# A change to a kernel

A Trainium2 kernel in raw Bass. Each change is traced through the code before it is run; then its result is given, and at the end why.

## The inputs

From the reference program:

~~~python
kernel_name = 'mk_conv_attn_hybrid_d2_conv_nchw256_r2_53d833'
~~~

The reference program's inputs, by name, type and shape:

~~~text
x: float32 [4, 128, 32, 32]
L0_conv_theta_w: float32 [64, 128]
L0_conv_phi_w: float32 [64, 128]
L0_conv_proj_w: float32 [128, 128]
L1_attn_Wk: float32 [128, 128]
L1_attn_bk: float32 [128]
L1_attn_Wq: float32 [128, 128]
L1_attn_bq: float32 [128]
L1_attn_Wv: float32 [128, 128]
L1_attn_bv: float32 [128]
L1_ffn_Wg: float32 [128, 8]
L1_ffn_bg: float32 [8]
L1_ffn_W1: float32 [8, 128, 512]
L1_ffn_b1: float32 [8, 512]
L1_ffn_W2: float32 [8, 512, 128]
L1_ffn_b2: float32 [8, 128]
~~~

## The kernel

This version passes the check below. Parts that the changes do not touch are left out, as marked.

~~~python
import math
from contextlib import ExitStack
import concourse.bass as bass
from concourse import mybir
F32 = mybir.dt.float32
F16 = mybir.dt.float16
BF16 = mybir.dt.bfloat16
I32 = mybir.dt.int32
U32 = mybir.dt.uint32
ALU = mybir.AluOpType
ACT = mybir.ActivationFunctionType
AX = mybir.AxisListType
P = 128
B = 4
S = 1024
T = S // P
TT = B * T
PAIRS = T // 2
UNITS = 2 * B
# ... lines 20 to 23 left out
HALF = 512
VW = P + 1
# ... lines 26 to 28 left out
E = 8
HID = 512
HC = HID // P
TR = 2 * P
CAP = TT * P + TR
# ... lines 34 to 40 left out
ROW = 2 * P + 4
PADS = E + E
IN_BUFS = 8
Y_BUFS = 24
def build(nc, x, theta_w, phi_w, proj_w, Wk, bk, Wq, bq, Wv, bv, Wg, bg, W1, b1, W2, b2, out):
    ds = bass.ds
    with ExitStack() as ctx:
# ... lines 48 to 51 left out
        def sem(name):
            return ctx.enter_context(nc.semaphore(name))
        X = sb("X", [P, B, S], F32)
        X16 = sb("X16", [P, 2, S], F16)
        X16h, X16l = (X16[:, j] for j in range(2))
        TOK = sb("TOK", [P, TT, P], F32)
        ZZ = sb("ZZ", [P, TT, ROW], F16)
        ZN = ZZ[:, :, 2 * P:ROW].bitcast(I32)
        QK = sb("QK", [P, 3, 4, S], F16)
        QH, QL, KH, KL = (QK[:, :, j, :] for j in range(4))
        VH = sb("VH", [P, 4, T, VW], F16)
        VL = sb("VL", [P, 4, T, P], F16)
        EH = sb("EH", [P, 2, T, S], F16)
        EL = sb("EL", [P, 2, T, S], F16)
        E32 = sb("E32", [P, 2, S], F32)
        mx = sb("mx", [P, T], F32)
# ... lines 68 to 79 left out
        svec = sb("svec", [P, 2], F32)
# ... lines 81 to 104 left out
        picked = sb("picked", [P, E, T], F16)
        tri = sb("tri", [P, P], F16)
# ... lines 107 to 118 left out
        padid = sb("padid", [P, PADS, 2, 2], I32)
        zer = sb("zer", [P, 2, 2 * P], F16)
        EH0, EH1 = (EH[:, j].rearrange("p a b -> p (a b)") for j in range(2))
        EL0, EL1 = (EL[:, j].rearrange("p a b -> p (a b)") for j in range(2))
# ... lines 123 to 139 left out
        tabi = sb("tabi", [P, 2, FIRST + SECOND + REST], I32)
        padrow = sb("padrow", [P, E], I32)
        ones16f = sb("ones16f", [P, 2 * E], F32)
        W1H = sb("W1H", [P, E * HID], F16)
# ... lines 144 to 150 stand in the diff
        zT = EH0[:, IN_BUFS * 2 * ROW:IN_BUFS * 2 * ROW + 4 * TR].rearrange("p (b h r) -> p b h r", b=2, h=2)
        hh, hl = (EH1[:, at:at + 2 * HC * TR].rearrange("p (b r) -> p b r", b=2)
                  for at in (4 * TR, 4 * TR + 2 * HC * TR))
        y32 = [t.bitcast(F32)[:, TR * b:TR * (b + 1)].rearrange("p (q c) -> p q c", q=2)
               for t in (EL0, QK0[:, 8 * S:]) for b in range(t.shape[1] // (2 * TR))]
        yid = sb("yid", [P, Y_BUFS, 2], U32)
        VL0 = VL[:].rearrange("p a t c -> p (a t c)")
        half = EL1.shape[1] // 2
        yin = [t.bitcast(F32).rearrange("p (t s c) -> p t s c", t=T, s=2)
               for t in (EL1[:, 0:half], EL1[:, half:], VL0, EH0[:, half:])]
        zbuf = nc.dram_tensor("zbuf", [E * CAP + E * TR, ROW], F16, kind="Internal").ap()
        ybuf = nc.dram_tensor("ybuf", [2 * TT * P + PADS * TR, P], F32, kind="Internal").ap()
        SC = ps("SC", [P, 2, HALF])
        MX = ps("MX", [P, S])
        PV = ps("PV", [P, 2, HALF])
# ... lines 166 to 171 stand in the diff
        const_ready = sem("const_ready")
        zero_ready = sem("zero_ready")
        preset = sem("preset")
        vecs = sem("vecs")
        augmented = sem("augmented")
        aug_full = sem("aug_full")
# ... lines 178 to 183 stand in the diff
        w_hi = sem("w_hi")
        w_ready = sem("w_ready")
        x_hi = sem("x_hi")
        x_lo = sem("x_lo")
        mx_full = sem("mx_full")
        mx_free = sem("mx_free")
# ... lines 190 to 211 left out
        iotas = sem("iotas")
        tri_zero = sem("tri_zero")
        wexp_in = sem("wexp_in")
        wexp_scaled = sem("wexp_scaled")
        wexp_lo = sem("wexp_lo")
# ... lines 217 to 231 left out
        pad_static = sem("pad_static")
# ... lines 233 to 254 left out
        def slot(u):
            return (0, 2, 1)[u % 3]
# ... lines 257 to 289 left out
        def rows_half(h):
            return MX[:, h * HALF:(h + 1) * HALF].bitcast(F16)
        def rank_sums(c):
            return PR[:, 1, T * E:3 * T * E] if c < 2 else MX[:, HALF:HALF + 2 * E * T]
# ... lines 294 to 300 left out
        def second_half(g, p):
            if isinstance(g, int) and g == PAIRS * UNITS - 1:
                return g * 4 + p + 3
            return g * 4 + (p + 5)
        def late_pair(u, a, i):
            if isinstance(i, int) and i == 0:
# ... lines 307 to 310 left out
        def load_experts(engine, registers, j):
            n = len(registers)
            engine.load(registers, tabi[0:1, 1, ds(j, n)])
# ... lines 314 to 317 left out
        def _(sp):
# ... lines 319 to 321 left out
            for b in range(B):
                sp.dma_start(X[:, b, :], x[b]).then_inc(x_in[b], 16)
            for j, (w, bias) in enumerate(((Wq, bq), (Wk, bk), (Wv, bv))):
                sp.dma_start(W32[:, 2 + j, :], w).then_inc(b_in, 16)
# ... lines 326 to 365 stand in the diff
                sp.dma_start(rows_[:, :, 0:2 * P], zer[:]).then_inc(pad_done, 16)
                sp.dma_start(rows_[:, :, 2 * P:ROW], padid[:, e].bitcast(F16)).then_inc(pad_done, 16)
            def load_tile(j):
# ... lines 369 to 371 left out
                r = sp.value_load(tabi[0:1, 0, j:j + 1], min_val=0, max_val=(E * CAP + E * TR) // TR - 1)
                sp.dma_start(tin[:, b], zbuf[ds(r * TR, TR), :].rearrange("(q p) r -> p q r", q=2)) \
                    .then_inc(tin_full[b], 16)
            H = T // 2
            def load_outputs(k, first, n):
                y_rows = ybuf[2 * P * first:2 * P * (first + n), :].rearrange("(t p s) c -> p t s c", p=P, s=2)
                t = first % T
                sp.dma_start(yin[first // T][:, t:t + n], y_rows).then_inc(y_in[k], 16)
            def store(k):
                sp.wait_ge(o_ready, k + 1)
                c = slice(k % 2 * HALF, (k % 2 + 1) * HALF)
                sp.dma_start(out[k // 2][:, c], X[:, k // 2, c]).then_inc(out_done, 16)
# ... lines 384 to 388 left out
            sp.wait_ge(pad_static, 16 * 2 * E)
# ... lines 390 to 415 left out
        def _(pool):
# ... lines 417 to 423 left out
            iot(ZN[:, :, 0], [[2 * P, TT]], base=0, channel_multiplier=2).then_inc(iotas, 1)
            nc.gpsimd.memset(padid[:, :, :, 1], 2 * E).then_inc(iotas, 1)
            iot(padid[:, :, :, 0], [[TR, PADS], [P, 2]], base=2 * TT * P - 1, channel_multiplier=1) \
                .then_inc(iotas, 1)
            nc.gpsimd.memset(zer[:], 0.0).then_inc(iotas, 1)
            kw = dict(channel_multiplier=0, allow_small_or_imprecise_dtypes=True)
            iot(iota_e[:], [[1, E], [0, T]], base=0, **kw).then_inc(iotas, 1)
            iot(tile_ends[:], [[TR, MT]], base=0, **kw).then_inc(iotas, 1)
            iot(iotaj[:], [[1, REST]], base=0, **kw).then_inc(iotas, 1)
            iot(ecap[:], [[CAP, E]], base=0, **kw).then_inc(iotas, 1)
            iot(ecapt[:], [[CT, E]], base=0, **kw).then_inc(iotas, 1)
            iot(start[:], [[CAP, E]], base=0, **kw).then_inc(iotas, 1)
            nc.gpsimd.memset(restart[:], 1.0).then_inc(iotas, 1)
            nc.gpsimd.memset(ones16f[:], 1.0).then_inc(iotas, 1)
            nc.gpsimd.memset(tri[:], 1.0).then_inc(tri_zero, 1)
            pool.wait_ge(tri_zero, 1)
            pool.wait_ge(iotas, 12)
            nc.gpsimd.affine_select(out=tri[:], in_=tri[:], compare_op=ALU.is_gt, fill=0.0, base=0,
                                    pattern=[[1, P]], channel_multiplier=-1).then_inc(iotas, 1)
            nc.gpsimd.memset(restart[:, :, 0:1], 0.0).then_inc(iotas, 1)
# ... lines 444 to 450 left out
            pool.wait_ge(pick_zero, 1)
            for r in (0, 32):
                k = slice(r, r + E)
# ... lines 454 to 459 stand in the diff
                    nc.gpsimd.indirect_dma_start(
                        out=zbuf, out_offset=bass.IndirectOffsetOnAxis(ap=posi[:, q, t:t + 1], axis=0),
                        in_=ZZ[:, t, :], in_offset=None).then_inc(scattered[t // T], 16)
            IN_UNIT = 4
            for s in STEPS:
                u, a, _, _ = roles(s)
                before = pair_before(s)
                if s >= UNITS or (u is None and a is None and before is None):
                    continue
                def normalise(a_, i):
                    n = i + (PAIRS * a_ + 1)
                    t = ds(i * 2 + T * (a_ % B), 2)
                    k = ds(i * 2, 2)
                    def wide(r, first=0):
                        return r.unsqueeze(2).to_broadcast([P, 2, P - first])
                    pool.wait_ge(mv_ready, 2 * i + (T * a_ + 2))
                    nc.gpsimd.tensor_tensor(ZC[:], TOK[:, t, :], wide(mv[:, a_ % 2, k, 0]), ALU.subtract) \
# ... lines 477 to 481 left out
                def split_last(i):
                    pool.wait_ge(z_ready, i + 1)
                    t = T * (a % B) + 2 * i
                    nc.gpsimd.tensor_tensor(ZZ[:, t:t + 2, P + 1:2 * P], (Z, ZC)[i % 2][:, :, 1:P], ZZ[:, t:t + 2, 1:P],
                                            ALU.subtract).then_inc(z_split, 1)
                def split(a_, i):
                    pool.wait_ge(zh_ready, i + (PAIRS * a_ + 1))
                    t = ds(i * 2 + T * (a_ % B), 2)
                    nc.gpsimd.tensor_tensor(ZZ[:, t, P + 1:2 * P], Z[:, :, 1:P], ZZ[:, t, 1:P], ALU.subtract) \
                        .then_inc(z_split, 1)
                def e_low(w, i):
                    pool.wait_ge(sc_free, second_half(i + PAIRS * w, 1) + 2)
                    c = slice(HALF, S)
                    nc.gpsimd.tensor_tensor(EL[:, w % 2, ds(i * 2, 2), c], E32h[1], EH[:, w % 2, ds(i * 2, 2), c],
                                            ALU.subtract).then_inc(e32_free[1], 1)
                def pair(i, before):
                    if before is not None:
                        normalise(*before)
                        split(*before)
                    late = late_pair(u, a, i)
# ... lines 502 to 530 stand in the diff
                                pool.wait_ge(rows_ready, 1)
                                scatter(0, 2)
                            pair(i, (a, i - 1))
                        scatter(2, 2)
# ... lines 535 to 542 stand in the diff
                        scatter(IN_UNIT * (i + 1), IN_UNIT)
                        split_last(i)
            for b in range(1, B):
                pool.wait_ge(rows_ready, b + 1)
# ... lines 547 to 557 left out
        def _(pe):
            def mm(o, w, r, start, stop):
                return nc.tensor.matmul(o, w, r, start=start, stop=stop)
# ... lines 561 to 564 left out
            for s in STEPS:
                u, a, m, v = roles(s)
                n_mx = mx_pairs(s)
                def residual_stream():
                    pe.wait_ge(x_in[v], 16)
                    pe.wait_ge(mx_free, n_mx)
                    for t in range(T):
                        last = nc.tensor.transpose(MX[:, t * P:(t + 1) * P], X[:, v, t * P:(t + 1) * P], ident32[:])
                    last.then_inc(mx_full, 1)
# ... lines 574 to 576 left out
                def transposes(i):
                    bank, _ = product(v, "rows")
                    o_ = rows_product()
                    pe.wait_ge(pr_free[bank], used(v, "rows", i) + 1)
                    pe.wait_ge(z_split, i + (PAIRS * (v - B) + 2))
                    for h in range(2):
                        for q in range(2):
                            t = i * 2 + (T * (v % B) + q)
                            at = h * 256 + q * P
                            last = mm(o_[:, at:at + P], ZZ[:, ds(t, 1), h * P:(h + 1) * P], ident16[:], True, True)
                    last.then_inc(pr_full[bank], 1)
                def stream():
                    return (KH[:, slot(v)], KL[:, slot(v)]) if lay else (X16h, X16l)
                def values(i):
# ... lines 591 to 595 left out
                    for q in range(2):
                        c = i * 256 + q * P
                        o_ = o[:, q * P:(q + 1) * P]
                        mm(o_, xh[:, ds(c, P)], W16[:, lay, 2, 0, :], True, False)
                        mm(o_, xh[:, ds(c, P)], W16[:, lay, 2, 1, :], False, False)
                        last = mm(o_, xl[:, ds(c, P)], W16[:, lay, 2, 0, :], False, True)
                    last.then_inc(pr_full[bank], 1)
                def projected(name, i):
                    bank, o_ = product(v, name)
                    j = 0 if name == "queries" else 1
                    pe.wait_ge(pr_free[bank], used(v, name, i) + 1)
                    xh, xl = stream()
                    mm(o_, W16[:, lay, j, 0, :], xh[:, ds(i * 256, 256)], True, False)
                    mm(o_, W16[:, lay, j, 0, :], xl[:, ds(i * 256, 256)], False, False)
# ... lines 610 to 618 stand in the diff
                    w = slot(x)
                    n = i + PAIRS * x
                    kh = KH[:, w, ds(i * 256 + p * P, P)]
                    kl = KL[:, w, ds(i * 256 + p * P, P)]
                    if h == 0:
                        pe.wait_ge(sc_free, p + 1 if x == 0 and isinstance(i, int) and i == 0 else first_half(n, p))
                    else:
                        pe.wait_ge(sc_free, second_half(n, p))
                    c = slice(h * HALF, (h + 1) * HALF)
                    o_ = SC[:, p, :]
                    mm(o_, kh, QH[:, w, c], True, False)
                    if x >= B:
                        mm(o_, kh, QL[:, w, c], False, False)
                        last = mm(o_, kl, QH[:, w, c], False, True)
                    else:
                        last = mm(o_, kl, QL[:, w, c], False, True)
                    last.then_inc(sc_full, 1)
                def outputs(i, p):
                    pe.wait_ge(pv_free, i * 2 + (T * a + p + 1))
                    o_ = PV[:, p, 0:VW]
                    for j in range(T):
                        e = ds(i * 256 + p * P, P)
                        mm(o_, EH[:, a % 2, j, e], VH[:, a % 4, j, :], j == 0, False)
                        mm(o_[:, 0:P], EH[:, a % 2, j, e], VL[:, a % 4, j, :], False, False)
                        last = mm(o_, EL[:, a % 2, j, e], VH[:, a % 4, j, :], False, j == T - 1)
                    last.then_inc(pv_full, 1)
                def router(o_, c):
                    mm(o_, X16h[:, c], WG16[:, 0, :], True, False)
                    mm(o_, X16l[:, c], WG16[:, 0, :], False, False)
                    return mm(o_, X16h[:, c], WG16[:, 1, :], False, True)
                def logits(i):
                    bank, o_ = product(v, "logits")
# ... lines 651 to 654 left out
                    for t in range(2 * i, 2 * i + 2):
                        last = router(o_[:, t * E:(t + 1) * E], slice(t * P, (t + 1) * P))
                    if i == PAIRS - 1:
                        last.then_inc(pr_full[bank], 1)
                def rank(c):
# ... lines 660 to 662 left out
                    else:
                        pe.wait_ge(mx_free, n_mx + 3)
                    flat = picked[:].rearrange("p e t -> p (e t)")
                    mm(rank_sums(c)[:, 0:E * T], tri[:], flat, True, True)
                    mm(rank_sums(c)[:, E * T:], ones16[:, 0:P], flat, True, True).then_inc(rank_full, 1)
                def rows_whole():
                    for h in range(2):
                        if h == 0:
                            pe.wait_ge(mx_free, n_mx + 1)
                        elif s > UNITS:
                            pe.wait_ge(rank_read, B - 1)
                        for t in range(h * PAIRS, (h + 1) * PAIRS):
                            if t % 2 == 0:
                                pe.wait_ge(z_split, t // 2 + (PAIRS * (v - B) + 2))
                            for k in range(2):
                                at = k * HALF + t % PAIRS * P
                                last = nc.tensor.transpose(rows_half(h)[:, at:at + P],
                                                           ZZ[:, T * (v % B) + t, k * P:(k + 1) * P], ident16[:])
                        last.then_inc(mx_full, 1)
                def logits_whole():
                    if s > UNITS:
                        full, o_ = last_logits, MX[:, 0:T * E]
                    else:
                        bank, o_ = product(v, "logits")
# ... lines 687 to 689 left out
                    for h in range(2):
                        pe.wait_ge(mx_free, n_mx + h + 2)
                        for t in range(h * PAIRS, (h + 1) * PAIRS):
                            last = router(o_[:, t * E:(t + 1) * E], slice(t * P, (t + 1) * P))
                    last.then_inc(full, 1)
                if a is None and v is None or s == UNITS + 1:
                    continue
                if s == -1:
                    pe.wait_ge(preset, 5)
# ... lines 699 to 704 stand in the diff
                        scores(u, i, 0, 0)
                    if first and v is not None and v < B:
                        residual_stream()
                    if v is not None and B <= v < UNITS:
# ... lines 709 to 713 left out
                    if first and m is not None:
# ... lines 715 to 718 left out
                    if first and a is not None:
# ... lines 720 to 737 left out
                    if first and v is not None and v < B:
# ... lines 739 to 774 left out
                if s == 0:
                    pe.wait_ge(aug_copied, 1)
                    mm(GR[:, 2 * P:3 * P], WT32[:, 0, :], WT32[:, 1, :], True, True).then_inc(gram_full, 1)
                with pe.Fori(2, PAIRS) as i:
                    pair(i, False, rest=True)
            FT = [PR[:, h, :].bitcast(F16) for h in range(2)]
            def rows_T(j, b, n):
# ... lines 782 to 784 left out
                for h in range(2):
                    for q in range(2):
                        at = h * TR + q * P
                        last = nc.tensor.transpose(FT[b % 2][:, at:at + P], tin[:, b, q, h * P:(h + 1) * P], ident16[:])
                last.then_inc(zt_full, 1)
            def hidden(j, b, first):
                pe.wait_ge(zt_ready, j + 1)
                if not first:
                    pe.wait_ge(hl_ready, j - 1)
                e = expert(pe, tile_expert, b)
                for c in range(HC):
                    o_ = WIDE[b % 2][:, c * TR:(c + 1) * TR]
                    w = ds(e * HID + c * P, P)
                    mm(o_, W1H[:, w], zT[:, b % 2, 0, :], True, False)
                    mm(o_, W1H[:, w], zT[:, b % 2, 1, :], False, False)
                    last = mm(o_, W1L[:, w], zT[:, b % 2, 0, :], False, True)
                last.then_inc(h_full, 1)
            def output(j, b, first, carried_over=False):
                pe.wait_ge(hl_ready, j + 1)
                if not first:
                    pe.wait_ge(y_ready, j - 1)
                e = expert(pe, last_experts if carried_over else tile_expert, b % 2 if carried_over else b)
                both = [W2HL[:, ds(e * HC + c, 1), :, :] for c in range(HC)]
                mine = pick[:, ds(e, 1), :]
                for q in range(2):
                    o_ = MX[:, (b % 2) * HALF + q * TR:(b % 2) * HALF + (q + 1) * TR]
                    for c in range(HC):
                        k = slice(c * TR + q * P, c * TR + (q + 1) * P)
                        if c < HC - 1:
                            mm(o_, hh[:, b % 2, k], both[c], c == 0, False)
                            mm(o_[:, 0:P], hl[:, b % 2, k], both[c][:, :, 0, :], False, False)
                        else:
                            mm(o_[:, 0:P], hl[:, b % 2, k], both[c][:, :, 0, :], False, False)
                            mm(o_[:, 0:P], mine, B2[:], False, False)
                            last = mm(o_, hh[:, b % 2, k], both[c], False, True)
                last.then_inc(y_full, 1)
            pe.wait_ge(table_ready, 2)
            tile_expert = expert_registers(pe, "pe_expert", IN_BUFS)
            last_experts = expert_registers(pe, "pe_last_expert", 2)
            load_experts(pe, tile_expert, 0)
            pe.wait_ge(pr_free[0], uses_before(UNITS + 2, 0) + 1)
# ... lines 826 to 831 stand in the diff
            pe.wait_ge(rank_read, 2)
            rows_T(None, 1, 16)
            rows_T(2, 2, 16)
# ... lines 835 to 839 left out
            for j in range(2, R):
                hidden(j, j, False)
                if j == 2:
                    pe.wait_ge(last_logits_read, 1)
                    pe.wait_ge(wexp_lo, 2 * PAIRS)
# ... lines 845 to 872 left out
            for b in range(B):
                if b == 0:
                    pe.wait_ge(y_ready, NT)
                for t in range(T):
# ... lines 877 to 879 left out
                    last = nc.tensor.transpose(WIDE[b % 2][:, t * P:(t + 1) * P], TOK[:, T * b + t, :], ident32[:])
                    if t % PAIRS == PAIRS - 1:
                        last.then_inc(o_full, 1)
        @block.scalar
        def _(act):
            def cp(o, i_, scale=1.0):
                return nc.scalar.activation(o, i_, ACT.Copy, scale=scale)
            nc.scalar.preload_act_table_set("natural_log_exp_and_others")
            act.wait_ge(wt_full, 1)
            for j in range(2):
                for h in range(2):
                    cp(W16[:, 0, j, 0, CE * h:CE * h + CE], SC[:, 0, CE * j:CE * j + CE], WS)
            cp(W16[:, 0, 2, 0, :], SC[:, 0, P:2 * P], WS).then_inc(w_hi, 1)
            def later_weights():
                act.wait_ge(aug_full, 1)
                cp(WT32[:].rearrange("p a b -> p (a b)"), GR[:, 0:2 * P]).then_inc(aug_copied, 1)
                cp(W16[:, 1, 2, 0, :], W32[:, 4, :], WS)
                cp(WG16[:, 0, :], Wg32[:], WS).then_inc(w_hi, 1)
                act.wait_ge(b2_in, 32)
                act.wait_ge(b2_zeroed, 1)
                for r in (0, 32):
                    cp(B2[r:r + E, :], B232[r:r + E, :], WS).then_inc(b2_high, 1)
            def gram_high():
                act.wait_ge(gram_full, 1)
                cp(W16[:, 1, 0, 0, :], GR[:, 2 * P:3 * P], WS).then_inc(w_hi, 1)
            FT = [PR[:, h, 0:TR].bitcast(F16) for h in range(2)]
            def rows_T(j):
                act.wait_ge(zt_full, j + 1)
                cp(zT[:, j % 2].rearrange("p h r -> p (h r)"), FT[j % 2]).then_inc(zt_ready, 1)
            for s in STEPS:
                u, a, m, v = roles(s)
                n_mx = mx_pairs(s)
                def high_x():
                    if v > 0:
                        for h in range(3):
                            act.wait_ge(pr_full[h], uses_before(v, h))
                    act.wait_ge(x_in[v], 16)
                    cp(X16h[:], X[:, v, :]).then_inc(x_hi, 1)
# ... lines 918 to 929 stand in the diff
                    o = X16 if v >= UNITS else QK[:, slot(v), 2:4, :]
                    cp(o[:, :, ds(i * 256, 256)], rows_product().rearrange("p (h c) -> p h c", h=2)) \
                        .then_inc(pr_free[bank], 1)
                def values(i):
                    bank, product_ = product(v, "values")
                    act.wait_ge(pr_full[bank], used(v, "values", i) + 1)
                    cp(VH[:, v % 4, ds(i * 2, 2), 0:P], product_, 1 / WS).then_inc(pr_high[bank], 1)
                def projected(name, i):
                    bank, product_ = product(v, name)
                    act.wait_ge(pr_full[bank], used(v, name, i) + 1)
                    c = ds(i * 256, 256)
                    if name == "queries":
                        cp(QH[:, slot(v), c], product_, 1 / WS).then_inc(pr_high[bank], 1)
                    else:
                        cp(KH[0:CE, slot(v), c], product_[0:CE, :], 1 / WS)
                        cp(KL[CE:P, slot(v), c], product_[CE:P, :], 1 / WS).then_inc(pr_high[bank], 1)
                def exponentials(x, i, p, h):
                    g = i + PAIRS * x
                    sc = SCALE[0 if x < B else 1]
                    c = slice(h * HALF, (h + 1) * HALF)
                    if h == 0:
                        act.wait_ge(sc_full, p + 1 if x == 0 and isinstance(i, int) and i == 0 else first_half(g, p))
# ... lines 952 to 956 left out
                    nc.scalar.activation(EH[:, x % 2, ds(i * 2 + p, 1), c], SC[:, p, :], ACT.Exp, scale=sc) \
                        .then_inc(sc_free, 1)
                def rstds(a_, i):
                    k = i + (PAIRS * a_ + 1)
                    act.wait_ge(mv_ready, 2 * i + (T * a_ + 2))
                    nc.scalar.activation(lnv[:], mv[:, a_ % 2, ds(i * 2, 2), 1], ACT.Ln, bias=lnc[:, 0:1]) \
# ... lines 963 to 965 left out
                routed = v is not None and v >= UNITS and not whole(v)
                def pair(i, before, first=False):
                    late = late_pair(u, a, i)
# ... lines 969 to 976 stand in the diff
                        transposed(3 * i)
                    if u is not None:
                        exponentials(u, i, 1, 0)
                    if before is not None:
                        rstds(*before)
                    if late is not None:
                        exponentials(*late, 0, 1)
                    if routed and i == 0:
                        transposed(1)
                    if v is not None and v < UNITS:
                        values(i)
                    if late is not None:
                        exponentials(*late, 1, 1)
                    if routed and i == 0:
                        transposed(2)
                    if v is not None and v < UNITS:
# ... lines 993 to 999 stand in the diff
                    n = PAIRS * (a_ - UNITS + 2) + i
                    act.wait_ge(shifted, n + 1)
                    act.wait_ge(z_split, PAIRS * a_ + i + (1 if n == 0 else 0))
                    for q in range(2):
                        k = 2 * i + q
                        t = T * (a_ % B) + k
                        for o_ in ((Z, ZC)[n % 2][:, q, 1:P], ZZ[:, t, 1:P]):
                            last = nc.scalar.activation(o_, TOK[:, t, 1:P], ACT.Identity,
                                                        scale=rstd[:, a_ % 2, k:k + 1], bias=nmr[:, a_ % 2, k:k + 1])
                    last.then_inc(z_ready, 1)
                def turned():
                    for h in range(2):
                        act.wait_ge(mx_full, n_mx + h + 1)
                        c = slice(h * HALF, (h + 1) * HALF)
                        cp(X16[:, :, c], rows_half(h).rearrange("p (k c) -> p k c", k=2)).then_inc(mx_free, 1)
                def second_weights(i):
                    act.wait_ge(wexp_in, 16)
                    g = slice(i * T, (i + 1) * T)
                    cp(W2HL[:, g, 0, :], Xg[:, g, :], WS).then_inc(wexp_scaled, 1)
                if s == UNITS - 2:
                    pair(0, before, True)
                    for i in range(1, PAIRS):
                        pair(i, (a, i - 1))
# ... lines 1023 to 1025 left out
                    continue
                if s == UNITS - 1:
                    pair(0, before, True)
                    for i in range(1, PAIRS):
                        pair(i, (a, i - 1))
# ... lines 1031 to 1033 left out
                    continue
# ... lines 1035 to 1063 left out
            def gelu(j):
                b = j % 2
                act.wait_ge(h_full, j + 1)
                nc.scalar.activation(WIDE[b], WIDE[b], ACT.Gelu, scale=1 / WS).then_inc(h_ready, 1)
# ... lines 1068 to 1070 left out
                cp(hh[:, b, :], WIDE[b]).then_inc(hh_ready, 1)
# ... lines 1072 to 1078 left out
            for k in range(2 * B):
                act.wait_ge(o_full, k + 1)
                c = slice(k % 2 * HALF, (k % 2 + 1) * HALF)
                cp(X[:, k // 2, c], WIDE[k // 2 % 2][:, c]).then_inc(o_ready, 1)
        @block.vector
        def _(dve):
            nc.vector.memset(nvec[:], -1.0)
            nc.vector.memset(svec[:, 0:1], 1.0)
            nc.vector.memset(svec[:, 1:2], WS).then_inc(vecs, 1)
            nc.vector.memset(ones16[:], 1.0).then_inc(const_ready, 1)
            nc.vector.memset(B2[:], 0.0).then_inc(b2_zeroed, 1)
            dve.wait_ge(vecs, 1)
            nc.vector.memset(nvec[0:1, :], 0.0)
            nc.vector.memset(svec[0:1, 0:1], 1.0 / CST)
            nc.vector.memset(svec[0:1, 1:2], WS / CST).then_inc(vecs, 1)
# ... lines 1094 to 1096 left out
            nc.vector.memset(rec[:], 0.0).then_inc(mx_free, 1)
            nc.vector.memset(lnc[:, 0:1], EPS)
            nc.vector.memset(lnc[:, 1:2], math.log(RK)).then_inc(sc_free, 2)
            nc.vector.memset(lnv[:], 0.0).then_inc(e32_free[0], 1)
            nc.vector.memset(Z[:], 0.0).then_inc(e32_free[1], 1)
            nc.vector.memset(nt[:], 0.0).then_inc(pr_free[0], 1)
            nc.vector.memset(r0[:], 0.0).then_inc(pr_free[1], 1)
# ... lines 1104 to 1109 stand in the diff
                    w = W16[:, 0, j, :, CE * h:CE * h + CE]
                    nc.vector.scalar_tensor_tensor(out=w[:, 1, :], in0=SC[:, 0, CE * j:CE * j + CE], scalar=WS,
# ... lines 1112 to 1117 stand in the diff
                nc.vector.scalar_tensor_tensor(out=W32[:, 2:5, :], in0=W0b[:], scalar=nvec[:, 0:1],
                                               in1=W32[:, 2:5, :], op0=ALU.mult, op1=ALU.add)
                dve.wait_ge(g_in, 48)
                nc.vector.scalar_tensor_tensor(out=Wg32[:], in0=Wg0b[:], scalar=nvec[:, 0:1], in1=Wg32[:],
                                               op0=ALU.mult, op1=ALU.add).then_inc(vecs, 1)
                dve.wait_ge(vecs, 3)
                nc.vector.tensor_scalar(Wg32[:], Wg32[:], svec[:, 0:1], None, ALU.mult)
                nc.vector.tensor_scalar(W32[:, 2:5, :], W32[:, 2:5, :], svec[:, 0:1], None, ALU.mult) \
                    .then_inc(augmented, 1)
            def later_weights():
                dve.wait_ge(w_hi, 3)
                for o, i_ in ((W16[:, 1, 0, :, :], GR[:, 2 * P:3 * P]), (W16[:, 1, 2, :, :], W32[:, 4, :])):
                    nc.vector.scalar_tensor_tensor(out=o[:, 1, :], in0=i_, scalar=WS, in1=o[:, 0, :], op0=ALU.mult,
                                                   op1=ALU.subtract).then_inc(w_ready, 1)
                nc.vector.scalar_tensor_tensor(out=WG16[:, 1, :], in0=Wg32[:], scalar=WS, in1=WG16[:, 0, :],
                                               op0=ALU.mult, op1=ALU.subtract).then_inc(w_ready, 1)
                dve.wait_ge(b2_high, 2)
                r = slice(32, 32 + E)
                nc.vector.scalar_tensor_tensor(out=B2[r, :], in0=B232[r, :], scalar=WS, in1=B2[r, :], op0=ALU.mult,
                                               op1=ALU.subtract).then_inc(b2_ready, 1)
            dve.wait_ge(const_ready, 2)
            dve.wait_ge(iotas, 14)
# ... lines 1140 to 1145 left out
            def tops(c):
# ... lines 1147 to 1152 left out
                nc.vector.tensor_tensor(gap[:, c, :], top[:, :, 1], top[:, :, 0], ALU.subtract).then_inc(gap_ready, 1)
                link(nc.vector.memset(spare[:], 0.0))
                link(nc.vector.tensor_copy(topf[:], topi[:, :, 0:2].rearrange("p t s -> p s t")))
            def picks(c):
                nc.vector.tensor_copy(ZN[:, T * c:T * c + T, 1], topf[:, 0, :])
                for q in range(2):
                    last = nc.vector.tensor_tensor(hot[:, q], iota_e[:],
# ... lines 1160 to 1167 left out
            def place(c):
# ... lines 1169 to 1177 left out
                last = nc.vector.tensor_tensor(start[:], rank_base[:, :, T - 1],
                                               sums_[:, E * T:].rearrange("p (e t) -> p e t", e=E)[:, :, T - 1], ALU.add)
                last.then_inc(rank_read, 1)
                dve.wait_ge(rank_read, c + 1)
                for q in range(2):
                    last = nc.vector.tensor_tensor(mine[:, q], hot[:, q], rows[:], ALU.mult)
                link(last)
                for q in range(2):
                    last = nc.vector.reduce_sum(posf[:, q, :], mine[:, q].rearrange("p e t -> p t e"), AX.X)
                link(last)
                nc.vector.tensor_copy(posi[:, :, T * c:T * c + T], posf[:]).then_inc(rows_ready, 1)
            def counted_tiles(o, op, less):
                link(nc.vector.scalar_tensor_tensor(out=cnt[:], in0=start[:], scalar=float(less), in1=ecap[:],
                                                    op0=ALU.subtract, op1=ALU.subtract))
                link(nc.vector.tensor_tensor(over[:], cnt[:].unsqueeze(2).to_broadcast([P, E, MT]),
                                             tile_ends[:].unsqueeze(1).to_broadcast([P, E, MT]), op))
                link(nc.vector.reduce_sum(o, over[:], AX.X))
            def table(at, n, segs):
                j0 = slice(at, at + n)
# ... lines 1197 to 1199 left out
                link(nc.vector.tensor_tensor(skip[:, 0:segs], bases[:, 1:segs + 1], bases[:, 0:segs], ALU.subtract))
                link(nc.vector.tensor_tensor(skip[:, 0:segs], skip[:, 0:segs], tiles[:, 0:segs], ALU.subtract))
# ... lines 1202 to 1205 left out
                nc.vector.reduce_sum(tabf[:, 1, j0], past, AX.X)
                link(nc.vector.reduce_sum(tabf[:, 0, j0], jump, AX.X))
# ... lines 1208 to 1214 left out
            def full_tiles(at, n):
                link(nc.vector.tensor_tensor(bases[:, 0:E], ecapt[:], done[:], ALU.add))
                link(nc.vector.tensor_tensor(tiles[:, 0:E], takes[:], done[:], ALU.subtract))
                table(at, n, E)
                link(nc.vector.tensor_scalar(upto[:], ends[:, 0:E], float(n), None, ALU.min))
                nc.vector.tensor_tensor(takes[:, 1:E], upto[:, 1:E], upto[:, 0:E - 1], ALU.subtract)
                link(nc.vector.tensor_copy(takes[:, 0:1], upto[:, 0:1]))
                link(nc.vector.tensor_tensor(done[:], done[:], takes[:], ALU.add))
            def last_counts():
                link(nc.vector.tensor_tensor(bases[:, 0:E], ecapt[:], done[:], ALU.add))
                link(nc.vector.tensor_tensor(bases[:, E:2 * E], ecapt[:], touched[:], ALU.add))
                link(nc.vector.tensor_tensor(tiles[:, 0:E], touched[:], done[:], ALU.subtract))
                counted_tiles(takes[:], ALU.is_gt, 0)
                link(nc.vector.tensor_tensor(tiles[:, E:2 * E], takes[:], touched[:], ALU.subtract))
            for s in STEPS:
                u, a, m, v = roles(s)
                n_mx = mx_pairs(s)
# ... lines 1232 to 1237 stand in the diff
                    return nc.vector.scalar_tensor_tensor(out=o, in0=i_, scalar=scale, in1=hi, op0=ALU.mult,
                                                          op1=ALU.subtract)
                def values(i):
                    bank, product_ = product(v, "values")
                    dve.wait_ge(pr_high[bank], highs(v, "values", i) + 1)
                    low(VL[:, v % 4, ds(i * 2, 2), :], product_.rearrange("p (t c) -> p t c", c=P),
                        VH[:, v % 4, ds(i * 2, 2), 0:P]).then_inc(pr_free[bank], 1)
                def queries(i):
                    bank, product_ = product(v, "queries")
                    dve.wait_ge(pr_high[bank], highs(v, "queries", i) + 1)
                    c = ds(i * 256, 256)
                    r_ = slice(CE if v < B else 0, P)
                    low(QL[r_, slot(v), c], product_[r_, :], QH[r_, slot(v), c]).then_inc(pr_free[bank], 1)
                def keys(i):
                    bank, product_ = product(v, "keys")
                    dve.wait_ge(pr_high[bank], highs(v, "keys", i) + 1)
                    c = ds(i * 256, 256)
                    r_ = slice(CE, P)
                    low(KH[r_, slot(v), c], product_[r_, :], KL[r_, slot(v), c]).then_inc(pr_free[bank], 1)
# ... lines 1257 to 1263 stand in the diff
                        dve.wait_ge(row_in[h], 16 * PAIRS * m)
                    nc.vector.tensor_scalar(mx16[:, h, :], mx[:, PAIRS * h:PAIRS * (h + 1)],
                                            -1.0 / (TOP if m < B else CST), None, ALU.mult).then_inc(mx_scaled, 1)
# ... lines 1267 to 1270 left out
                def e_low(i):
                    g = i + PAIRS * u
                    dve.wait_ge(sc_free, (2 if g == 0 else first_half(g, 1)) + 2)
                    c = slice(0, HALF)
                    nc.vector.tensor_tensor(EL[:, u % 2, ds(i * 2, 2), c], E32h[0], EH[:, u % 2, ds(i * 2, 2), c],
                                            ALU.subtract).then_inc(e32_free[0], 1)
                def e_low_late(w, i):
                    dve.wait_ge(sc_free, second_half(i + PAIRS * w, 1) + 2)
                    c = slice(HALF, S)
                    nc.vector.tensor_tensor(EL[:, w % 2, 2 * i:2 * i + 2, c], E32h[1],
                                            EH[:, w % 2, 2 * i:2 * i + 2, c], ALU.subtract).then_inc(e32_free[1], 1)
# ... lines 1282 to 1285 left out
                def residual(i, p):
                    k = i * 2 + (T * a + p)
                    t = ds(i * 2 + (T * (a % B) + p), 1)
# ... lines 1289 to 1291 left out
                def statistics(i, p):
                    nc.vector.bn_stats(stats[:, p, :], TOK[:, ds(i * 2 + (T * (a % B) + p), 1), :]) \
# ... lines 1294 to 1314 left out
                def split(a_, i):
# ... lines 1316 to 1318 left out
                    nc.vector.tensor_tensor(ZZ[:, t:t + 2, P + 1:2 * P], (Z, ZC)[n % 2][:, :, 1:P], ZZ[:, t:t + 2, 1:P],
                                            ALU.subtract).then_inc(z_split, 1)
# ... lines 1321 to 1330 left out
                def second_weights(i):
                    dve.wait_ge(wexp_scaled, PAIRS + (i + 2) % PAIRS + 1)
                    g = slice(i * T, (i + 1) * T)
                    nc.vector.scalar_tensor_tensor(out=W2HL[:, g, 1, :], in0=Xg[:, g, :], scalar=WS,
                                                   in1=W2HL[:, g, 0, :], op0=ALU.mult, op1=ALU.subtract) \
                        .then_inc(wexp_lo, 1)
# ... lines 1337 to 1339 left out
                def pair(i, before):
# ... lines 1341 to 1441 left out
            def low_halves(j):
# ... lines 1443 to 1446 left out
                nc.vector.tensor_tensor(hl[:, b, :], WIDE[b], hh[:, b, :], ALU.subtract).then_inc(hl_ready, 1)
            def output(j):
# ... lines 1449 to 1456 left out
                nc.vector.reduce_sum(y32[b], sums, AX.X).then_inc(y_ready, 1)
# ... lines 1458 to 1519 left out
~~~

## The check

Each version is built for the chip and then run in the instruction-level simulator with its race detector on. The run must end, and the outputs must be finite and agree with the reference within bounds. A version can fail by a data race, a semaphore race, a deadlock, NaN or inf, wrong values, a read of memory that it has not written, or a refusal by the build. The simulator fills memory that was never written with NaN and refuses most reads of bytes that still belong to an earlier tile.

## Change 1, to the kernel above

~~~diff
--- before.py
+++ after.py
@@ -144,7 +144,8 @@
         W1L = sb("W1L", [P, E * HID], F16)
         QK0 = QK[:].rearrange("p a b c -> p (a b c)")
         W2HL = QK0[:, 0:8 * S].rearrange("p (g k d) -> p g k d", g=E * HC, k=2)
-        W10b = [t[:].bitcast(F32) for t in (W1H, W1L)]
+        W10b = [EH1[:, h * PAIRS * S:(h + 1) * PAIRS * S].bitcast(F32) for h in range(2)]
+        W1w = EL1.bitcast(F32)
         Xw = X[:].rearrange("p a b -> p (a b)")
         Xg = Xw.rearrange("p (g d) -> p g d", g=E * HC)
         tin = EH0[:, 0:IN_BUFS * 2 * ROW].rearrange("p (b q r) -> p b q r", q=2, r=ROW)
@@ -166,6 +167,7 @@
         PR = ps("PR", [P, 2, HALF])
         GR = PV[:, 1, 0:3 * P]
         WIDE = [t[:].rearrange("p b n -> p (b n)") for t in (SC, PV)]
+        first_maxima = (WIDE[0], MX[:])
         x_in = [sem(f"x_in{b}") for b in range(B)]
         w_in = sem("w_in")
         b_in = sem("b_in")
@@ -178,6 +180,7 @@
         aug_copied = sem("aug_copied")
         gram_full = sem("gram_full")
         w1_in = sem("w1_in")
+        w1_row_in = sem("w1_row_in")
         w1_zeroed = sem("w1_zeroed")
         w1_augmented = sem("w1_augmented")
         wt_full = sem("wt_full")
@@ -326,40 +329,40 @@
                 sp.dma_start(W0b[:, j, :], w[0, :].partition_broadcast(P)).then_inc(b_in, 16)
             sp.dma_start(Wg32[:], Wg).then_inc(g_in, 16)
             sp.dma_start(Wg0b[:], Wg[0, :].partition_broadcast(P)).then_inc(g_in, 16)
+            sp.dma_start(W1w.rearrange("p (e h) -> p e h", e=E), W1.rearrange("e d h -> d e h")).then_inc(w1_in, 16)
+            for e in range(E):
+                sp.dma_start(W10b[e // PAIRS][1:P, e % PAIRS * HID:(e % PAIRS + 1) * HID],
+                             W1[e, 0, :].partition_broadcast(P - 1)).then_inc(w1_row_in, 16)
             sp.wait_ge(b_in, 16 * 6)
             for j, bias in enumerate((bq, bk, bv)):
                 sp.dma_start(W32[0:1, 2 + j, :], bias).then_inc(b_in, 16)
             sp.wait_ge(g_in, 16 * 2)
             sp.dma_start(Wg32[0:1, :], bg).then_inc(g_in, 16)
-            for e in range(E):
-                sp.dma_start(W10b[e // PAIRS][:, e % PAIRS * HID:(e % PAIRS + 1) * HID],
-                             W1[e, 0, :].partition_broadcast(P)).then_inc(w1_in, 16)
-            sp.wait_ge(iotas, 7)
-            unused = zbuf[E * CAP:, :].rearrange("(n q p) r -> n p q r", q=2, p=P)
-            for n in range(E):
-                sp.dma_start(unused[n, :, :, 0:2 * P], zer[:]).then_inc(pad_static, 16)
-                sp.dma_start(unused[n, :, :, 2 * P:ROW], padid[:, E + n].bitcast(F16)).then_inc(pad_static, 16)
             for r in (0, 32):
                 sp.dma_start(B232[r:r + E, :], b2).then_inc(b2_in, 16)
+            sp.wait_ge(w1_in, 16)
+            sp.dma_start(W1w[0:1], b1).then_inc(w1_in, 16)
+            def unused_tiles():
+                sp.wait_ge(iotas, 7)
+                unused = zbuf[E * CAP:, :].rearrange("(n q p) r -> n p q r", q=2, p=P)
+                for n in range(E):
+                    sp.dma_start(unused[n, :, :, 0:2 * P], zer[:]).then_inc(pad_static, 16)
+                    sp.dma_start(unused[n, :, :, 2 * P:ROW], padid[:, E + n].bitcast(F16)).then_inc(pad_static, 16)
             def row(m, h):
                 sp.wait_ge(mx_scaled, 2 * m + h + 1)
                 for t in range(PAIRS):
                     c = h * HALF + t * P
                     sp.dma_start(QL[0:1, slot(m), c:c + P], mx16[:, h, t:t + 1]).then_inc(row_in[h], 16)
             for m in range(UNITS):
-                if m == UNITS - 1:
-                    sp.wait_ge(wexp_lo, PAIRS)
-                    sp.dma_start(Xw.rearrange("p (e c d) -> p e c d", e=E, c=HC),
-                                 W2.rearrange("e (c h) d -> h e c d", c=HC)).then_inc(wexp_in, 16)
                 row(m, 0)
                 if m == 2:
                     sp.wait_ge(x_lo, B)
                     sp.wait_ge(mx_full, mx_base(1) + 1)
-                    sp.dma_start(Xw.rearrange("p (e h) -> p e h", e=E), W1.rearrange("e d h -> d e h")).then_inc(w1_in, 16)
+                    sp.dma_start(Xw.rearrange("p (e c d) -> p e c d", e=E, c=HC),
+                                 W2.rearrange("e (c h) d -> h e c d", c=HC)).then_inc(wexp_in, 16)
                 row(m, 1)
-                if m == 2:
-                    sp.wait_ge(w1_in, 16 * (1 + E))
-                    sp.dma_start(Xw[0:1], b1).then_inc(w1_in, 16)
+                if m == 0:
+                    unused_tiles()
             def pad(e):
                 r = sp.value_load(padrow[0:1, e:e + 1], min_val=e * CAP, max_val=e * CAP + TT * P)
                 rows_ = zbuf[ds(r, TR), :].rearrange("(q p) r -> p q r", q=2)
@@ -454,6 +457,17 @@
                 nc.gpsimd.tensor_copy(pick[k], ident32[k, k].unsqueeze(2).to_broadcast([E, E, P])) \
                     .then_inc(picks_made, 1)
                 pool.wait_ge(picks_made, r // 32 + 1)
+            pool.wait_ge(w1_zeroed, 2)
+            pool.wait_ge(w1_row_in, 16 * E)
+            pool.wait_ge(w1_in, 32)
+            for i in range(PAIRS):
+                c = slice(i * S, (i + 1) * S)
+                nc.gpsimd.tensor_tensor(W1w[:, c], W1w[:, c], W10b[i // 2][:, i % 2 * S:(i % 2 + 1) * S],
+                                        ALU.subtract).then_inc(w1_augmented, 1)
+            for i in range(PAIRS):
+                pool.wait_ge(wexp_scaled, i + 1)
+                c = slice(i * S, (i + 1) * S)
+                nc.gpsimd.tensor_tensor(W1L[:, c], W1w[:, c], W1H[:, c], ALU.subtract).then_inc(wexp_lo, 1)
             def scatter(first, n):
                 for k in range(first, first + n):
                     t, q = divmod(k, 2)
@@ -502,29 +516,7 @@
                     if late is not None:
                         e_low(*late)
                 if s < UNITS - 1:
-                    def low_weights(i):
-                        pool.wait_ge(wexp_scaled, i + 1)
-                        c = ds(i * S, S)
-                        nc.gpsimd.tensor_tensor(W1L[:, c], Xw[:, c], W1H[:, c], ALU.subtract).then_inc(wexp_lo, 1)
-                    if s == 3:
-                        pool.wait_ge(w1_in, 16 * (2 + E))
-                        for t in W10b:
-                            nc.gpsimd.memset(t[0:1, :], 0.0).then_inc(w1_zeroed, 1)
-                        pool.wait_ge(w1_zeroed, 2)
-                    def expert_rows(i):
-                        c = slice(i * S, (i + 1) * S)
-                        nc.gpsimd.tensor_tensor(Xw[:, c], Xw[:, c], W10b[i // 2][:, i % 2 * S:(i % 2 + 1) * S],
-                                                ALU.subtract).then_inc(w1_augmented, 1)
                     pair(0, before)
-                    if s == 3:
-                        expert_rows(0)
-                    if s == 5:
-                        low_weights(0)
-                    if s == 3:
-                        for i in range(1, PAIRS):
-                            pair(i, (a, i - 1))
-                            expert_rows(i)
-                        continue
                     if s == UNITS - 2:
                         for i in range(1, PAIRS):
                             if i == PAIRS - 1:
@@ -535,8 +527,6 @@
                         continue
                     with pool.Fori(1, PAIRS) as i:
                         pair(i, None if a is None else (a, i - 1))
-                        if s == 5:
-                            low_weights(i)
                 else:
                     pair(0, before)
                     for i in range(PAIRS - 1):
@@ -610,9 +600,13 @@
                     last = mm(o_, W16[:, lay, j, 1, :], xh[:, ds(i * 256, 256)], False, True)
                     last.then_inc(pr_full[bank], 1)
                 def maxima(i, p):
-                    pe.wait_ge(mx_free, i * 2 + (n_mx + p + 1))
+                    if s == -1:
+                        pe.wait_ge(mx_free, i * 2 + (n_mx + p) if p else i * 2 + n_mx)
+                    else:
+                        pe.wait_ge(mx_free, i * 2 + (n_mx + p + 1))
+                    o_ = first_maxima[p] if s == -1 else MX
                     for h in range(2):
-                        last = mm(MX[:, h * HALF:(h + 1) * HALF], QH[:, slot(m), ds(i * 256 + p * P, P)],
+                        last = mm(o_[:, h * HALF:(h + 1) * HALF], QH[:, slot(m), ds(i * 256 + p * P, P)],
                                   KH[:, slot(m), h * HALF:(h + 1) * HALF], True, True)
                     last.then_inc(mx_full, 1)
                 def scores(x, i, p, h):
@@ -699,6 +693,8 @@
                 routed = v is not None and v >= UNITS and not whole(v)
                 def pair(i, first, second=False, rest=False):
                     late = late_pair(u, a, i)
+                    if first and u == 0:
+                        pe.wait_ge(mx_free, n_mx)
                     if first and u is not None:
                         pe.wait_ge(row_in[0], 16 * PAIRS * (u + 1))
                     if u is not None:
@@ -826,6 +822,7 @@
             rows_T(None, 0, 16)
             rows_whole()
             pe.wait_ge(sc_free, 2 + 4 * PAIRS * UNITS)
+            pe.wait_ge(wexp_lo, PAIRS)
             hidden(0, 0, True)
             logits_whole()
             pe.wait_ge(pr_free[1], uses_before(UNITS + B - 1, 1) + 1)
@@ -918,12 +915,13 @@
                 def residual_stream():
                     act.wait_ge(mx_full, n_mx)
                     cp(TOK[:, T * v:T * v + T, :], MX[:]).then_inc(mx_free, 1)
-                if s == 4:
-                    act.wait_ge(w1_augmented, PAIRS)
                 def first_weights(i):
+                    if isinstance(i, int):
+                        act.wait_ge(vecs, 2)
+                    act.wait_ge(w1_augmented, i + 1)
                     c = ds(i * S, S)
-                    cp(W1H[:, c], Xw[:, c], svec[:, 1:2])
-                    cp(Xw[:, c], Xw[:, c], svec[:, 1:2]).then_inc(wexp_scaled, 1)
+                    cp(W1H[:, c], W1w[:, c], svec[:, 1:2])
+                    cp(W1w[:, c], W1w[:, c], svec[:, 1:2]).then_inc(wexp_scaled, 1)
                 def transposed(i):
                     bank, product_ = product(v, "rows")
                     act.wait_ge(pr_full[bank], used(v, "rows", i) + 1)
@@ -969,8 +967,12 @@
                     if u is not None:
                         exponentials(u, i, 0, 0)
                     if first and v is not None and v < B:
-                        residual_stream()
-                        high_x()
+                        if s < 0:
+                            high_x()
+                            residual_stream()
+                        else:
+                            residual_stream()
+                            high_x()
                     if v is not None and B <= v < UNITS:
                         transposed(i)
                     if routed and i < 2:
@@ -993,7 +995,7 @@
                         projected("queries", i)
                     if v is not None and v < B:
                         projected("keys", i)
-                    if s == 4:
+                    if s == -1:
                         first_weights(i)
                 before = pair_before(s)
                 def normalise(a_, i):
@@ -1104,6 +1106,7 @@
             nc.vector.memset(mv[:], 0.0).then_inc(pr_free[2], 1)
             nc.vector.memset(nt2[:], 0.0).then_inc(pv_free, 2)
             nc.vector.memset(rstd[:], 0.0).then_inc(z_split, 1)
+            nc.vector.memset(W10b[0][0:1], 0.0).then_inc(w1_zeroed, 1)
             dve.wait_ge(w_hi, 1)
             for j in range(2):
                 for h in range(2):
@@ -1112,6 +1115,7 @@
                                                    in1=w[:, 0, :], op0=ALU.mult, op1=ALU.subtract)
             nc.vector.scalar_tensor_tensor(out=W16[:, 0, 2, 1, :], in0=SC[:, 0, P:2 * P], scalar=WS,
                                            in1=W16[:, 0, 2, 0, :], op0=ALU.mult, op1=ALU.subtract).then_inc(w_ready, 1)
+            nc.vector.memset(W10b[1][0:1], 0.0).then_inc(w1_zeroed, 1)
             def augment():
                 dve.wait_ge(vecs, 2)
                 dve.wait_ge(b_in, 16 * 9)
@@ -1232,6 +1236,8 @@
                 if v is not None and v < B:
                     dve.wait_ge(x_hi, v + 1)
                     nc.vector.tensor_tensor(X16l[:], X[:, v, :], X16h[:], ALU.subtract).then_inc(x_lo, 1)
+                if s == 1:
+                    dve.wait_ge(wexp_lo, PAIRS)
                 if a is not None and a < B:
                     dve.wait_ge(mx_free, mx_pairs(a - 2) + 1)
                 def low(o, i_, hi, scale=1 / WS):
@@ -1257,7 +1263,9 @@
                 def maxima(i, p):
                     dve.wait_ge(mx_full, i * 2 + (n_mx + p + 1))
                     t = i * 2 + p
-                    nc.vector.reduce_max(mx[:, t:t + 1], MX[:], AX.X).then_inc(mx_free, 1)
+                    if s == -1 and t == 0:
+                        dve.wait_ge(mx_free, n_mx + 1)
+                    nc.vector.reduce_max(mx[:, t:t + 1], first_maxima[p] if s == -1 else MX[:], AX.X).then_inc(mx_free, 1)
                 def scaled(h):
                     dve.wait_ge(mx_free, n_mx + PAIRS * (h + 1) + 1)
                     if m > 0:
~~~

### Trace

1. The diff, in order.
- W10b moves from W1H/W1L to EH1, and W1w is EL1 as fp32.
- `first_maxima` = (SC, MX).
- New semaphore `w1_row_in`.
- SP loads W1, its row-0 broadcasts and b1 at the start. The unused tiles follow row(0,1). The W2 load moves to m == 2.
- Pool subtracts and forms W1L before its steps; its blocks at s == 3 and s == 5 go.
- PE maxima at s == -1 use SC for p = 0. PE gains `mx_free` at u == 0 and `wexp_lo` before hidden(0).
- ACT runs `first_weights` at s == -1, and high_x comes before residual for s < 0.
- DVE gains two memsets, a `wexp_lo` wait at s == 1 and a `mx_free` wait at t == 0.

2. Shapes. EH1 and EL1 hold T*S = 8192 fp16 per partition. W1w is therefore 4096 fp32 = E*HID. Each W10b half is 4*1024 fp16 = 2048 fp32 = four experts of 512. Expert 7 lands at half 1, columns 1536:2048. Pool's i = 3 reads W10b[1][:, 1024:2048] against W1w[:, 3072:4096], which is experts 6 and 7. The indices agree.

3. Who writes every byte of W10b and W1w? Rows 1..127 come from eight DMAs (`w1_row_in` 128). Row 0 comes from the two DVE memsets (`w1_zeroed` 2). The DMAs start at partition 1, so they never touch row 0. W1w is filled by one DMA; `sp.wait_ge(w1_in, 16)` stands before b1 overwrites row 0, and Pool waits for 32. The skill's DMA page counts only a full increment as landed, and each wait here is for the full total. Nothing is read unwritten.

4. Exchange between Pool and ACT. Pool subtracts i = 0..3, each raising `w1_augmented`. ACT pair i waits for i+1, writes W1H, scales W1w in place and raises `wexp_scaled`. Pool waits for i+1, then writes W1L and raises `wexp_lo`. Trip 0: 1, 1, 1. Trip 2: 3, 3, 3. Trip 3: 4, 4, 4. All subtractions precede Pool's first wait on ACT, so no cycle forms. ACT reads svec column 1; `act.wait_ge(vecs, 2)` is met by the increment on the memset of svec[0:1, 1:2], itself behind `vecs` 1.

5. Can Pool's early block stall the start? It needs SP, whose earlier waits are only b_in, g_in and w1_in, all DMA. It needs the DVE memsets; the second follows `w_hi` 1, raised at ACT's start. The writer of `pick_zero` is left out, but that wait already stood at this place, before all of Pool's steps. ACT at s == -1 needs nothing from Pool's steps. This closes.

6. Is EH1 or EL1 reused too soon? The index is unit % 2, so unit 1 at its own step s == 1 is first. ACT writes EH1 there, having passed `w1_augmented` 4 at s == -1, which covers Pool's reads, the memsets and the row DMAs. DVE's e_low writes EL1 after `dve.wait_ge(wexp_lo, PAIRS)`. Pool writes EL1 in its own later instructions, whose `sc_free` waits need ACT increments that come behind DVE's e_low, and so behind that `wexp_lo` wait. The old contents are finished.

7. What step numbers hold? `mx_pairs(a - 2) + 1` covers unit a's residual, so v = s + 2 and the first step is -2. The initial increment makes mx_free 1, and residual of v = 0 makes it 2. At s == -1, n_mx = 2, m = 0 and v = 1.

8. Maxima at s == -1.
- PE's residual waits for mx_free 2 and makes mx_full 2.
- Maxima (0,0) waits for mx_free 2, writes SC and makes mx_full 3.
- DVE waits for mx_full 3, then mx_free 3 (ACT's residual copy), reduces and makes 4.
- (0,1) waits for 3: MX has been copied out.
- (1,0) waits for 4: SC has been reduced.
- (1,1) waits for 5: MX has been reduced.
- The last, (3,1), waits for 2+6+1 = 9: (2,1)'s reduction gave 3+6 = 9.

Could DVE's first increment stand in for ACT's? The t == 0 wait forbids it, so 3 has one source. `scaled(0)` waits for 2+4+1 = 7 = 3 + four reductions, which also holds.

9. Is SC idle when maxima (0,0) writes it? It held the weight transposes. ACT's reads end in `w_hi`, and DVE's reads follow that and end in `w_ready`. PE's products use W16 low halves before any QH exists; the waiting line itself is in the part left out. DVE's fixed instruction order puts all reads of SC before that increment. No scores run at s == -1, since u is None.

10. Scores at s == 0 for (0,0) wait for sc_free 1, given at the start, and for row_in[0]. These alone would overwrite SC under the last reduction. `if first and u == 0: pe.wait_ge(mx_free, n_mx)` stands in front; n_mx = 3 + 8 = 11 is reached by the eighth reduction. Bank collisions, which the skill's PSUM page calls an error, are excluded there too.

11. Swapping high_x and residual on ACT. high_x waits for x_in and for earlier products' pr_full, and PE issued those in the step before. PE's residual transposes need only x_in and the earlier mx_free. Neither waits on the other, so no cycle follows. The DVE expression `t == 0` could meet a loop register, yet the same body slices `mx[:, t:t + 1]`, where register indices elsewhere use ds; t is probably a Python int. Even a repeated wait for 3 would be harmless.

12. The W2 load at m == 2 overwrites X. `x_lo` B ends the high and low reads of all four units. `mx_full` at mx_base(1)+1 ends the s == 1 transposes, which are of v = 3. Removing `wexp_lo` there costs nothing, since W1 no longer lives in X. ACT's second weights still wait for wexp_in 16.

13. Could DVE's `wexp_lo` increments meet the PAIRS waits? DVE passes its own PAIRS wait at s == 1 before any of them. PE's added wait before hidden(0) orders W1H (through wexp_scaled and Pool) and W1L. In `wexp_scaled`, ACT is the only source and Pool's targets are its first four increments.

14. The unused tiles are issued after row(0,1); iotas 7 comes from Pool's opening instructions, and SP still waits for the full pad_static before the later stage. No early consumer of those tiles is printed.

15. Weighing. No certain fault was found. The riskiest new access is the s == 0 score write into SC after the borrowed maxima, closed by the `mx_free` wait at u == 0; next is EL1's loan to W1w, closed by DVE's `wexp_lo` wait. Remaining doubt lies in left-out lines, chiefly the w_ready wait and the DVE loop form. The forecast is a pass.

Verdict before the run: it passes the check (chance of passing: 83 in 100).

### Result

The version passed the check. It also gave the right result on a Trainium2 chip.

## Why change 1 passed

A near version failed with a semaphore race:

~~~text
SemaphoreRace: PE (I-2357) waits for semaphore $124 mx_free >= 3, which can be met by Activation (I-10081) (incremented it to 3) and also by DVE (I-11681) (incremented it to 4): on hardware the wait may pass after either.
~~~

From that version to this one:

~~~diff
--- before.py
+++ after.py
@@ -1264,4 +1264,6 @@
                     dve.wait_ge(mx_full, i * 2 + (n_mx + p + 1))
                     t = i * 2 + p
+                    if s == -1 and t == 0:
+                        dve.wait_ge(mx_free, n_mx + 1)
                     nc.vector.reduce_max(mx[:, t:t + 1], first_maxima[p] if s == -1 else MX[:], AX.X).then_inc(mx_free, 1)
                 def scaled(h):
~~~

The weak place is the opening of s == -1, where p = 0 maxima go to SC. PE issues maxima (0,0) at `mx_free` >= 2 without waiting for ACT to copy the residual out of MX. ACT's `cp(TOK[...], MX[:]).then_inc(mx_free, 1)` and DVE's first reduction of SC could then finish in either order.

PE's next wait, for maxima (0,1), is n_mx + 1 = 3, and it guards a write into MX. Only ACT's increment shows that MX is free. The passing version holds DVE's first reduction behind `dve.wait_ge(mx_free, n_mx + 1)`, so the third count can come only from ACT and DVE makes the fourth. Later increments in that step all come from DVE, in order.

The near version lacks that wait. Its message names a PE wait for `mx_free >= 3` that Activation can meet and DVE can also meet. The instructions are likely the residual copy and the first reduction, since the added line gates that reduction. With DVE first, PE could overwrite MX before the copy ends; that harm was not run.

The rule, from the message: a wait must not be satisfiable by either one of two engines' increments that nothing orders. The PE guard at `u == 0` protects SC at the next step by waiting for 11, that is 3 plus eight reductions.

The trace in hindsight. The forecast was right. Step 8 decided it: it asked whether DVE's increment could stand in for ACT's at 3 and named the added wait, which is exactly what the near version lacks. Recounting gives the same values: 2, 3, 4, 5 and 9 for the PE waits, 7 for `scaled(0)`, 11 at s == 0. Step 5 rested on the unprinted writer of `pick_zero`, step 9 on the unprinted `w_ready` wait, step 11 on an unprinted DVE loop form, and step 12 on the unprinted `mx_base`. The pass settles these doubts for the check, and the chip run gave the right result.

To carry over. When a buffer is borrowed so that a consumer no longer waits for another engine's release, recount each value of the shared semaphore and check that only the intended engine can supply the count guarding the old buffer.
